# A change to a kernel

A Trainium2 kernel in Tile for eight cores. Each change is traced through the code before it is run; then its result is given, and at the end why.

## The inputs

From the reference program:

~~~python
kernel_name = 'mk_seq_postln_d1_jaxref_r4_1df04d'
~~~

The reference program's inputs, by name, type and shape, before any split over the cores:

~~~text
L0_attn_hidden: bfloat16 [8, 2048, 256]
L0_attn_Wk: bfloat16 [256, 256]
L0_attn_Wv: bfloat16 [256, 256]
L0_attn_Wr: bfloat16 [256, 256]
L0_attn_Wo: bfloat16 [256, 256]
L0_attn_time_decay: bfloat16 [256]
L0_attn_time_first: bfloat16 [256]
L0_attn_time_mix_key: bfloat16 [256]
L0_attn_time_mix_value: bfloat16 [256]
L0_attn_time_mix_receptance: bfloat16 [256]
L0_ffn_ln1_g: bfloat16 [256]
L0_ffn_ln1_b: bfloat16 [256]
L0_ffn_w1: bfloat16 [1024, 256]
L0_ffn_b1: bfloat16 [1024]
L0_ffn_ln2_g: bfloat16 [1024]
L0_ffn_ln2_b: bfloat16 [1024]
L0_ffn_w2: bfloat16 [256, 1024]
L0_ffn_b2: bfloat16 [256]
~~~

## The kernel

This version passes the check below.

~~~python
from concourse import mybir
from concourse.masks import make_identity
F32 = mybir.dt.float32
BF = mybir.dt.bfloat16
AF = mybir.ActivationFunctionType
OP = mybir.AluOpType
AX = mybir.AxisListType
ENG = mybir.EngineType
P = 128
T = 2048
D = 256
HF = 1024
C = 512
NCH = T // C
JT = C // P
EPS = 1e-5
NEG = -1e38
def input_shard_spec():
    return {"L0_attn_hidden": (("core_a", "core_b", "hbm"), None, None)}
def kernel(tc, ins, outs):
    nc = tc.nc
    out = outs[0]
    x = ins["L0_attn_hidden"]
    V, S, G, PE = nc.vector, nc.scalar, nc.gpsimd, nc.tensor
    from contextlib import ExitStack
    with ExitStack() as es:
        cst = es.enter_context(tc.sbuf_pool(name="cst", bufs=1))
        wk = es.enter_context(tc.sbuf_pool(name="wk", bufs=2))
        pp = es.enter_context(tc.psum_pool(name="pp", bufs=2))
        def ps(tag):
            return pp.tile([P, 512], F32, name=tag, tag=tag)
        every = [nc.dram_tensor(f"ev{c}", [8, P, JT * D], BF) for c in range(NCH)]
        cc = es.enter_context(
            tc.collective(replica_groups=[list(range(8))], shared_outs=[e[:, :, :] for e in every], sems=NCH)
        )
        es.enter_context(tc.manual_schedule(engines={ENG.Activation}))
        xt = []
        for c in range(NCH):
            t = cst.tile([P, JT, D], BF, name=f"xt{c}")
            nc.sync.dma_start(out=t[:], in_=x[0, c * C:(c + 1) * C, :].rearrange("(j p) d -> p j d", p=P))
            xt.append(t)
        wr_, wk_, wv_, wo_ = (cst.tile([P, 2, D], BF, name=n) for n in ("wr", "wk", "wv", "wo"))
        for t, n in ((wr_, "Wr"), (wk_, "Wk"), (wv_, "Wv")):
            nc.scalar.dma_start(out=t[:], in_=ins["L0_attn_" + n][:, :].rearrange("(k p) d -> p k d", p=P))
        vrow = cst.tile([38, P], BF, name="vrow")
        r0 = 0
        off = {}
        for n, k in (("attn_time_mix_receptance", 2), ("attn_time_mix_key", 2), ("attn_time_mix_value", 2),
                     ("attn_time_decay", 2), ("attn_time_first", 2), ("ffn_ln1_g", 2), ("ffn_ln1_b", 2),
                     ("ffn_b1", 8), ("ffn_ln2_g", 8), ("ffn_ln2_b", 8)):
            nc.gpsimd.dma_start(out=vrow[r0:r0 + k, :], in_=ins["L0_" + n][:].rearrange("(k p) -> k p", p=P))
            off[n] = r0
            r0 += k
        w1n = cst.tile([P, 8, D], BF, name="w1n")
        nc.sync.dma_start(out=w1n[:], in_=ins["L0_ffn_w1"][:, :].rearrange("(a p) d -> p a d", p=P))
        w2n = cst.tile([P, 2, HF], BF, name="w2n")
        nc.sync.dma_start(out=w2n[:], in_=ins["L0_ffn_w2"][:, :].rearrange("(a p) f -> p a f", p=P))
        nc.sync.dma_start(out=wo_[:], in_=ins["L0_attn_Wo"][:, :].rearrange("(k p) d -> p k d", p=P))
        b2b = cst.tile([P, D], BF, name="b2b")
        nc.sync.dma_start(out=b2b[:], in_=ins["L0_ffn_b2"][:].rearrange("(o d) -> o d", o=1).broadcast_to([P, D]))
        idb = cst.tile([P, P], BF, name="idb")
        make_identity(nc, idb[:])
        idf = cst.tile([P, P], F32, name="idf")
        V.tensor_copy(idf[:], idb[:])
        onesf = cst.tile([P, P], F32, name="onesf")
        V.memset(onesf[:], 1.0 / (HF * D))
        onesb = cst.tile([P, P], BF, name="onesb")
        V.memset(onesb[:], 1.0 / HF)
        mhalf = cst.tile([P, 16], F32, name="mhalf")
        V.memset(mhalf[:], -0.5)
        xT = cst.tile([P, 2, T + 1], BF, name="xT")
        V.memset(xT[:, :, 0:1], 0.0)
        mx = [cst.tile([P, T + 1], F32, name=f"mx{i}") for i in range(2)]
        den = [cst.tile([P, T + 1], BF, name=f"den{i}") for i in range(2)]
        num = [cst.tile([P, T + 1], BF, name=f"num{i}") for i in range(2)]
        for i in range(2):
            V.memset(mx[i][:, 0:1], NEG)
            V.memset(den[i][:, 0:1], 0.0)
            V.memset(num[i][:, 0:1], 0.0)
        pv = pp.tile([P, 38], BF, name="pv", tag="misc")
        PE.transpose(pv[:], vrow[:], idb[:38, :38])
        vec = cst.tile([P, 38], F32, name="vec")
        V.tensor_copy(vec[:], pv[:])
        vecb = cst.tile([P, 38], BF, name="vecb")
        V.tensor_copy(vecb[:], pv[:])
        def vcol(n, i):
            return vec[:, off[n] + i:off[n] + i + 1]
        def tload(c):
            p = pp.tile([P, 2, C], BF, name="ptr", tag="misc")
            for k in range(2):
                for j in range(JT):
                    PE.transpose(p[:, k, j * P:(j + 1) * P], xt[c][:, j, k * P:(k + 1) * P], idb[:])
            S.copy(xT[:, :, 1 + c * C:1 + (c + 1) * C], p[:])
        tload(0)
        omt = cst.tile([P, 6], F32, name="omt")
        V.tensor_scalar(omt[:], vec[:, 0:6], -1.0, 1.0, op0=OP.mult, op1=OP.add)
        mixw = {}
        for q, (n, t) in enumerate((("r", wr_), ("k", wk_), ("v", wv_))):
            a = cst.tile([P, 2, D], BF, name=f"wa_{n}")
            b = cst.tile([P, 2, D], BF, name=f"wb_{n}")
            for k in range(2):
                V.tensor_scalar(a[:, k, :], t[:, k, :], vec[:, 2 * q + k:2 * q + k + 1], None, op0=OP.mult)
                V.tensor_scalar(b[:, k, :], t[:, k, :], omt[:, 2 * q + k:2 * q + k + 1], None, op0=OP.mult)
            mixw[n] = (a, b)
        def proj(n, c, ct, tag):
            p = ps(tag)
            a, b = mixw[n]
            i = 0
            for w, o in ((a, 1), (b, 0)):
                for k in range(2):
                    PE.matmul(p[:], w[:, k, ct * P:(ct + 1) * P], xT[:, k, o + c * C:o + (c + 1) * C],
                              start=(i == 0), stop=(i == 3))
                    i += 1
            return p
        rg = [cst.tile([P, 2, C], BF, name=f"rg{c}") for c in range(NCH)]
        def gate(c):
            for ct in range(2):
                p = proj("r", c, ct, "misc")
                th = wk.tile([P, C], BF, name="th")
                S.activation(th[:], p[:], AF.Tanh, scale=0.5)
                G.tensor_scalar(rg[c][:, ct, :], th[:], 0.5, 0.5, op0=OP.mult, op1=OP.add)
        gate(0)
        tload(1)
        gate(1)
        td = cst.tile([P, 2], F32, name="td")
        o = off["attn_time_decay"]
        S.activation(td[:], vec[:, o:o + 2], AF.Exp)
        V.tensor_scalar(td[:], td[:], -1.0, None, op0=OP.mult)
        def tfc(ct):
            return vcol("attn_time_first", ct)
        def front(c, ct):
            st = {}
            k_ps = proj("k", c, ct, "k")
            v_ps = proj("v", c, ct, "misc")
            v = wk.tile([P, C], BF, name="v", bufs=4)
            S.copy(v[:], v_ps[:])
            o = c * C
            V.tensor_tensor_scan(mx[ct][:, 1 + o:1 + o + C], td[:, ct:ct + 1].to_broadcast([P, C]), k_ps[:],
                                 mx[ct][:, o:o + 1], op0=OP.add, op1=OP.max)
            w = wk.tile([P, C], F32, name="w")
            V.tensor_tensor(w[:], k_ps[:], mx[ct][:, o:o + C], op=OP.subtract)
            d2 = wk.tile([P, C], BF, name="d2")
            V.tensor_scalar(d2[:], w[:], td[:, ct:ct + 1], 0.0, op0=OP.subtract, op1=OP.min)
            m1 = wk.tile([P, C], BF, name="m1")
            V.tensor_scalar(m1[:], w[:], td[:, ct:ct + 1], 0.0, op0=OP.subtract, op1=OP.max)
            qa = wk.tile([P, C], BF, name="qa")
            V.tensor_scalar(qa[:], w[:], tfc(ct), 40.0, op0=OP.add, op1=OP.min)
            e2 = wk.tile([P, C], BF, name="e2")
            S.activation(e2[:], d2[:], AF.Exp)
            e1 = wk.tile([P, C], F32, name="e1")
            S.activation(e1[:], m1[:], AF.Exp, scale=-1.0)
            q = wk.tile([P, C], BF, name="q")
            S.activation(q[:], qa[:], AF.Exp)
            st.update(v=v, e2=e2, e1=e1, q=q)
            return st
        def mid(c, ct, st):
            o = c * C
            ev = wk.tile([P, C], BF, name="ev")
            G.tensor_tensor(ev[:], st["e2"][:], st["v"][:], op=OP.mult)
            V.tensor_tensor_scan(den[ct][:, 1 + o:1 + o + C], st["e1"][:], st["e2"][:], den[ct][:, o:o + 1],
                                 op0=OP.mult, op1=OP.add)
            dq = wk.tile([P, C], BF, name="dq")
            G.tensor_tensor(dq[:], den[ct][:, o:o + C], st["q"][:], op=OP.add)
            V.tensor_tensor_scan(num[ct][:, 1 + o:1 + o + C], st["e1"][:], ev[:], num[ct][:, o:o + 1],
                                 op0=OP.mult, op1=OP.add)
            qv = wk.tile([P, C], BF, name="qv")
            G.tensor_tensor(qv[:], st["q"][:], st["v"][:], op=OP.mult)
            nq = wk.tile([P, C], BF, name="nq")
            V.tensor_tensor(nq[:], qv[:], num[ct][:, o:o + C], op=OP.add)
            ld = wk.tile([P, C], F32, name="ld")
            S.activation(ld[:], dq[:], AF.Ln)
            rc = wk.tile([P, C], BF, name="rc")
            S.activation(rc[:], ld[:], AF.Exp, scale=-1.0)
            o1 = wk.tile([P, C], BF, name="o1")
            V.tensor_tensor(o1[:], nq[:], rc[:], op=OP.mult)
            rr = wk.tile([P, C], BF, name="rr", bufs=4)
            V.tensor_tensor(rr[:], o1[:], rg[c][:, ct, :], op=OP.mult)
            return rr
        def attn(c):
            sts = [front(c, ct) for ct in range(2)]
            return [mid(c, ct, sts[ct]) for ct in range(2)]
        def wo_ln(c, rrs):
            hn = cst.tile([P, JT, D], BF, name="hn", tag="hn", bufs=2)
            xc = cst.tile([P, JT, D], BF, name="xc", tag="xc", bufs=2)
            ph = pp.tile([P, 2, C], BF, name="ph", tag="misc")
            for h in range(2):
                p0 = ps("misc")
                mv = wk.tile([P, 2, 2], F32, name="mv")
                for jj in range(2):
                    j = 2 * h + jj
                    sl = p0[:, jj * D:(jj + 1) * D]
                    t0 = 1 + c * C + j * P
                    for k in range(2):
                        PE.matmul(sl[:, k * P:(k + 1) * P], xT[:, k, t0:t0 + P], idb[:], start=(k == 0),
                                  stop=False, skip_group_check=True)
                    for k in range(2):
                        PE.matmul(sl, rrs[k][:, j * P:(j + 1) * P], wo_[:, k, :], start=False, stop=(k == 1),
                                  skip_group_check=True)
                    bs = wk.tile([P, 6], F32, name="bs")
                    V.bn_stats(bs[:], sl)
                    V.bn_aggr(mv[:, jj, :], bs[:])
                va = wk.tile([P, 3, 2], F32, name="va")
                G.tensor_scalar(va[:, 0, :], mv[:, :, 1], 1.0 + EPS, EPS * EPS, op0=OP.mult, op1=OP.add)
                G.tensor_scalar(va[:, 1, :], mv[:, :, 1], 1.0, EPS, op0=OP.mult, op1=OP.add)
                rs = wk.tile([P, 3, 2], F32, name="rs")
                G.tensor_tensor(rs[:, 0:2, :], va[:, 0:2, :], mhalf[:, 0:4].rearrange("p (a b) -> p a b", a=2), op=OP.pow)
                G.tensor_tensor(va[:, 2, :], va[:, 0, :], rs[:, 0, :], op=OP.mult)
                G.tensor_tensor(rs[:, 2, :], va[:, 2, :], rs[:, 1, :], op=OP.mult)
                nb = wk.tile([P, 2], F32, name="nb")
                G.tensor_tensor(nb[:], mv[:, :, 0], rs[:, 0, :], op=OP.mult)
                G.tensor_scalar(nb[:], nb[:], -1.0, 0.0, op0=OP.mult, op1=OP.add)
                for jj in range(2):
                    j = 2 * h + jj
                    S.activation(hn[:, j, :], p0[:, jj * D:(jj + 1) * D], AF.Identity, bias=nb[:, jj:jj + 1],
                                 scale=rs[:, 0, jj:jj + 1])
                    for k in range(2):
                        PE.transpose(ph[:, k, j * P:(j + 1) * P], hn[:, j, k * P:(k + 1) * P], idb[:])
                    G.tensor_scalar(xc[:, j, :], hn[:, j, :], rs[:, 2, jj:jj + 1], 0.0, op0=OP.mult, op1=OP.add)
                    G.tensor_tensor(xc[:, j, :], xc[:, j, :], cd[:], op=OP.add)
            hT = cst.tile([P, 2, C], BF, name="hT", tag="hT", bufs=2)
            S.copy(hT[:], ph[:])
            return hT, xc
        def ffn(c, hT, xc):
            g = cst.tile([P, 8, C], BF, name="g", tag="g", bufs=2)
            for f in range(8):
                p = ps("f1")
                for k in range(2):
                    PE.matmul(p[:], w1T[:, k, f * P:(f + 1) * P], hT[:, k, :], start=(k == 0), stop=(k == 1))
                S.activation(g[:, f, :], p[:], AF.Gelu, bias=b1p[:, f:f + 1])
            y = cst.tile([P, JT, D], F32, name="y", tag="y", bufs=2)
            mv = wk.tile([P, JT, 2], F32, name="mv2")
            for j in range(JT):
                p = ps("f2")
                for f in range(8):
                    gs = g[:, f, j * P:(j + 1) * P]
                    PE.matmul(p[:, 0:D + 1], gs, w2c[:, f, :], start=(f == 0), stop=(f == 7), skip_group_check=True)
                    PE.matmul(p[:, 384:512], gs, gs, start=False, stop=(f == 7), skip_group_check=True)
                dg = wk.tile([P, P], F32, name="dg")
                ss = wk.tile([P, 3], F32, name="ss")
                V.scalar_tensor_tensor(dg[:], p[:, 384:512], HF * EPS, idf[:], op0=OP.add, op1=OP.mult,
                                       accum_out=ss[:, 0:1])
                V.tensor_scalar(ss[:, 1:2], p[:, D:D + 1], p[:, D:D + 1], -1.0 / HF, op0=OP.mult, op1=OP.mult)
                V.tensor_scalar(ss[:, 2:3], ss[:, 1:2], ss[:, 0:1], 0.1 * HF * EPS, op0=OP.add, op1=OP.max)
                c1 = wk.tile([P, 1], F32, name="c1")
                G.tensor_tensor(c1[:], ss[:, 2:3], mhalf[:, 0:1], op=OP.pow)
                V.scalar_tensor_tensor(y[:, j, :], p[:, 0:D], c1[:], xc[:, j, :], op0=OP.mult, op1=OP.add)
                bs = wk.tile([P, 6], F32, name="bs2")
                V.bn_stats(bs[:], y[:, j, :])
                V.bn_aggr(mv[:, j, :], bs[:])
            va = wk.tile([P, JT], F32, name="va2")
            G.tensor_scalar(va[:], mv[:, :, 1], 1.0, EPS, op0=OP.mult, op1=OP.add)
            rs = wk.tile([P, JT], F32, name="rs2")
            G.tensor_tensor(rs[:], va[:], mhalf[:, 0:JT], op=OP.pow)
            nb = wk.tile([P, JT], F32, name="nb2")
            G.tensor_tensor(nb[:], mv[:, :, 0], rs[:], op=OP.mult)
            G.tensor_scalar(nb[:], nb[:], -1.0, 0.0, op0=OP.mult, op1=OP.add)
            ob = cst.tile([P, JT * D], BF, name="ob", tag="ob", bufs=2)
            for j in range(JT):
                G.tensor_scalar(ob[:, j * D:(j + 1) * D], y[:, j, :], rs[:, j:j + 1], nb[:, j:j + 1],
                                op0=OP.mult, op1=OP.add)
            inc = cc.remote_dma_broadcast_einops(every[c][:, :, :], ob[:], remote_sem=cc.sems[c], repeat="R p f -> S R p f")
            return inc
        def store(c, inc):
            cc.wait_inc(cc.sems[c], inc, acquire=[every[c][:, :, :]])
            for r in range(8):
                nc.sync.dma_start(out=out[r, c * C:(c + 1) * C, :].rearrange("(j p) d -> p j d", p=P),
                                  in_=every[c][r, :, :].rearrange("p (j d) -> p j d", j=JT))
        S.preload_act_table_set("natural_log_exp_and_others")
        rr0 = attn(0)
        am = cst.tile([P, 2], F32, name="am")
        junk = wk.tile([P, 2048], BF, name="junk", tag="ta", bufs=1)
        S.activation(junk[:], w1n[:].rearrange("p a d -> p (a d)"), AF.Abs, accum_out=am[:, 0:1])
        S.activation(junk[:], w2n[:].rearrange("p a d -> p (a d)"), AF.Abs, accum_out=am[:, 1:2])
        pm = pp.tile([P, 2], F32, name="pm", tag="f2")
        PE.matmul(pm[:], onesf[:], am[:], start=True, stop=True)
        mean = cst.tile([P, 2], F32, name="mean")
        V.tensor_scalar(mean[:], pm[:], 1e-5, None, op0=OP.max)
        isc = cst.tile([P, 2], F32, name="isc")
        V.reciprocal(isc[:], mean[:])
        tern = []
        for i, w in enumerate((w1n, w2n)):
            a = wk.tile([P, 2048], BF, name="ta", bufs=1)
            b = wk.tile([P, 2048], BF, name="tb", bufs=1)
            wf = w[:].rearrange("p a d -> p (a d)")
            V.tensor_scalar(a[:], wf, isc[:, i:i + 1], 0.5, op0=OP.mult, op1=OP.is_gt)
            V.tensor_scalar(b[:], wf, isc[:, i:i + 1], -0.5, op0=OP.mult, op1=OP.is_lt)
            t = cst.tile([P, 2048], BF, name=f"tern{i}")
            V.tensor_tensor(t[:], a[:], b[:], op=OP.subtract)
            tern.append(t)
        w1r = cst.tile([P, 2, HF], BF, name="w1r")
        for k in range(2):
            p = pp.tile([P, HF], BF, name="pw", tag="f1")
            for a in range(8):
                PE.transpose(p[:, a * P:(a + 1) * P], tern[0][:, a * D + k * P:a * D + (k + 1) * P], idb[:])
            V.tensor_copy(w1r[:, k, :], p[:])
        w2r = cst.tile([P, 8, D], BF, name="w2r")
        for h in range(2):
            p = pp.tile([P, 4, D], BF, name="pw2", tag="f1")
            for a in range(4):
                f = 4 * h + a
                for k in range(2):
                    PE.transpose(p[:, a, k * P:(k + 1) * P], tern[1][:, k * HF + f * P:k * HF + (f + 1) * P], idb[:])
            V.tensor_copy(w2r[:, 4 * h:4 * h + 4, :], p[:])
        w1T = cst.tile([P, 2, HF], BF, name="w1T")
        gs1 = cst.tile([P, 2], F32, name="gs1")
        V.tensor_scalar(gs1[:], vec[:, off["ffn_ln1_g"]:off["ffn_ln1_g"] + 2], mean[:, 0:1], None, op0=OP.mult)
        for k in range(2):
            V.tensor_scalar(w1T[:, k, :], w1r[:, k, :], gs1[:, k:k + 1], None, op0=OP.mult)
        pb = pp.tile([P, 8], F32, name="pb", tag="f2")
        ob1 = off["ffn_ln1_b"]
        for f in range(8):
            for k in range(2):
                PE.matmul(pb[:, f:f + 1], w1r[:, k, f * P:(f + 1) * P], vecb[:, ob1 + k:ob1 + k + 1],
                          start=(k == 0), stop=(k == 1))
        b1p = cst.tile([P, 8], F32, name="b1p")
        V.scalar_tensor_tensor(b1p[:], pb[:], mean[:, 0:1], vec[:, off["ffn_b1"]:off["ffn_b1"] + 8],
                               op0=OP.mult, op1=OP.add)
        w2g = cst.tile([P, 8, D], BF, name="w2g")
        lb = cst.tile([P, 8, P], BF, name="lb")
        for f in range(8):
            G.tensor_scalar(w2g[:, f, :], w2r[:, f, :], vcol("ffn_ln2_g", f), 0.0, op0=OP.mult, op1=OP.add)
            G.tensor_copy(lb[:, f, :], vecb[:, off["ffn_ln2_b"] + f:off["ffn_ln2_b"] + f + 1].to_broadcast([P, P]))
        pc = pp.tile([P, 2, D], F32, name="pc", tag="f2")
        for f in range(8):
            PE.matmul(pc[:, 0, :], onesb[:], w2g[:, f, :], start=(f == 0), stop=(f == 7), skip_group_check=True)
        for f in range(8):
            PE.matmul(pc[:, 1, :], lb[:, f, :], w2r[:, f, :], start=(f == 0), stop=(f == 7), skip_group_check=True)
        cd = cst.tile([P, D], F32, name="cd")
        V.scalar_tensor_tensor(cd[:], pc[:, 1, :], mean[:, 1:2], b2b[:], op0=OP.mult, op1=OP.add)
        m32 = cst.tile([P, 1], F32, name="m32")
        V.tensor_scalar(m32[:], mean[:, 1:2], float(HF) ** 0.5, None, op0=OP.mult)
        w2c = cst.tile([P, 8, D + 1], BF, name="w2c")
        V.memset(w2c[:, :, D:D + 1], 1.0)
        cb = cst.tile([P, D], F32, name="cb")
        V.tensor_copy(cb[:], pc[:, 0, :])
        for f in range(8):
            t = wk.tile([P, D], F32, name="wct")
            G.tensor_tensor(t[:], w2g[:, f, :], cb[:], op=OP.subtract)
            G.tensor_scalar(w2c[:, f, 0:D], t[:], m32[:], 0.0, op0=OP.mult, op1=OP.add)
        rr1 = attn(1)
        pend = wo_ln(0, rr0)
        rrs = {1: rr1}
        incs = []
        for c in range(2, NCH + 2):
            S.preload_act_table_set("gelu_and_others")
            if c < NCH:
                tload(c)
                gate(c)
            incs.append(ffn(c - 2, *pend))
            if c < NCH:
                S.preload_act_table_set("natural_log_exp_and_others")
                rrs[c] = attn(c)
            if c - 1 < NCH:
                pend = wo_ln(c - 1, rrs[c - 1])
        for c in range(NCH):
            store(c, incs[c])
~~~

## The check

Each version is built for the chip and then run in the instruction-level simulator with its race detector on. The run must end, and the outputs must be finite and agree with the reference within bounds. A version can fail by a data race, a semaphore race, a deadlock, NaN or inf, wrong values, a read of memory that it has not written, or a refusal by the build. The simulator fills memory that was never written with NaN and refuses most reads of bytes that still belong to an earlier tile. Tile gives a tile its slot at its first write; tiles of one tag take their slots in the order in which the code first writes them, while other ready work may be reordered; a deadlock over slots is found when the kernel is built.

## Change 1, to the kernel above

~~~diff
--- before.py
+++ after.py
@@ -34,68 +34,95 @@
             tc.collective(replica_groups=[list(range(8))], shared_outs=[e[:, :, :] for e in every], sems=NCH)
         )
         es.enter_context(tc.manual_schedule(engines={ENG.Activation}))
-        xt = []
-        for c in range(NCH):
-            t = cst.tile([P, JT, D], BF, name=f"xt{c}")
-            nc.sync.dma_start(out=t[:], in_=x[0, c * C:(c + 1) * C, :].rearrange("(j p) d -> p j d", p=P))
-            xt.append(t)
+        def row(n, k):
+            return ins["L0_" + n][:].rearrange("(k p) -> k p", p=P)
+        xt = [cst.tile([P, JT, D], BF, name=f"xt{c}") for c in range(NCH)]
+        def ldx(c):
+            nc.sync.dma_start(out=xt[c][:], in_=x[0, c * C:(c + 1) * C, :].rearrange("(j p) d -> p j d", p=P))
+        idb = cst.tile([P, P], BF, name="idb")
+        make_identity(nc, idb[:])
         wr_, wk_, wv_, wo_ = (cst.tile([P, 2, D], BF, name=n) for n in ("wr", "wk", "wv", "wo"))
-        for t, n in ((wr_, "Wr"), (wk_, "Wk"), (wv_, "Wv")):
-            nc.scalar.dma_start(out=t[:], in_=ins["L0_attn_" + n][:, :].rearrange("(k p) d -> p k d", p=P))
-        vrow = cst.tile([38, P], BF, name="vrow")
+        def ldw(eng, t, n):
+            eng.dma_start(out=t[:], in_=ins["L0_attn_" + n][:, :].rearrange("(k p) d -> p k d", p=P))
+        vra = cst.tile([10, P], BF, name="vra")
+        vrb = cst.tile([28, P], BF, name="vrb")
+        off = {}
         r0 = 0
-        off = {}
         for n, k in (("attn_time_mix_receptance", 2), ("attn_time_mix_key", 2), ("attn_time_mix_value", 2),
-                     ("attn_time_decay", 2), ("attn_time_first", 2), ("ffn_ln1_g", 2), ("ffn_ln1_b", 2),
-                     ("ffn_b1", 8), ("ffn_ln2_g", 8), ("ffn_ln2_b", 8)):
-            nc.gpsimd.dma_start(out=vrow[r0:r0 + k, :], in_=ins["L0_" + n][:].rearrange("(k p) -> k p", p=P))
+                     ("attn_time_decay", 2), ("attn_time_first", 2)):
             off[n] = r0
+            r0 += k
+        def ldv(eng, n):
+            eng.dma_start(out=vra[off[n]:off[n] + 2, :], in_=row(n, 2))
+        ldx(0)
+        ldw(nc.scalar, wk_, "Wk")
+        ldv(nc.scalar, "attn_time_mix_key")
+        ldv(nc.sync, "attn_time_mix_value")
+        ldv(nc.sync, "attn_time_mix_receptance")
+        ldv(nc.scalar, "attn_time_decay")
+        ldv(nc.scalar, "attn_time_first")
+        ldw(nc.scalar, wv_, "Wv")
+        ldw(nc.sync, wr_, "Wr")
+        ldx(1)
+        r0 = 0
+        for n, k in (("ffn_ln1_g", 2), ("ffn_ln1_b", 2), ("ffn_b1", 8), ("ffn_ln2_g", 8), ("ffn_ln2_b", 8)):
+            nc.gpsimd.dma_start(out=vrb[r0:r0 + k, :], in_=row(n, k))
+            off[n] = 10 + r0
             r0 += k
         w1n = cst.tile([P, 8, D], BF, name="w1n")
         nc.sync.dma_start(out=w1n[:], in_=ins["L0_ffn_w1"][:, :].rearrange("(a p) d -> p a d", p=P))
         w2n = cst.tile([P, 2, HF], BF, name="w2n")
         nc.sync.dma_start(out=w2n[:], in_=ins["L0_ffn_w2"][:, :].rearrange("(a p) f -> p a f", p=P))
-        nc.sync.dma_start(out=wo_[:], in_=ins["L0_attn_Wo"][:, :].rearrange("(k p) d -> p k d", p=P))
+        ldw(nc.sync, wo_, "Wo")
+        ldx(2)
+        ldx(3)
         b2b = cst.tile([P, D], BF, name="b2b")
         nc.sync.dma_start(out=b2b[:], in_=ins["L0_ffn_b2"][:].rearrange("(o d) -> o d", o=1).broadcast_to([P, D]))
-        idb = cst.tile([P, P], BF, name="idb")
-        make_identity(nc, idb[:])
         idf = cst.tile([P, P], F32, name="idf")
         V.tensor_copy(idf[:], idb[:])
+        nib = cst.tile([P, P], BF, name="nib")
+        V.tensor_scalar(nib[:], idb[:], -1.0, None, op0=OP.mult)
+        mhalf = cst.tile([P, JT], F32, name="mhalf")
+        V.memset(mhalf[:], -0.5)
         onesf = cst.tile([P, P], F32, name="onesf")
         V.memset(onesf[:], 1.0 / (HF * D))
         onesb = cst.tile([P, P], BF, name="onesb")
         V.memset(onesb[:], 1.0 / HF)
-        mhalf = cst.tile([P, 16], F32, name="mhalf")
-        V.memset(mhalf[:], -0.5)
         xT = cst.tile([P, 2, T + 1], BF, name="xT")
         V.memset(xT[:, :, 0:1], 0.0)
-        mx = [cst.tile([P, T + 1], F32, name=f"mx{i}") for i in range(2)]
+        mx = [cst.tile([P, T + 1], BF, name=f"mx{i}") for i in range(2)]
         den = [cst.tile([P, T + 1], BF, name=f"den{i}") for i in range(2)]
         num = [cst.tile([P, T + 1], BF, name=f"num{i}") for i in range(2)]
         for i in range(2):
-            V.memset(mx[i][:, 0:1], NEG)
             V.memset(den[i][:, 0:1], 0.0)
             V.memset(num[i][:, 0:1], 0.0)
-        pv = pp.tile([P, 38], BF, name="pv", tag="misc")
-        PE.transpose(pv[:], vrow[:], idb[:38, :38])
-        vec = cst.tile([P, 38], F32, name="vec")
-        V.tensor_copy(vec[:], pv[:])
-        vecb = cst.tile([P, 38], BF, name="vecb")
-        V.tensor_copy(vecb[:], pv[:])
-        def vcol(n, i):
-            return vec[:, off[n] + i:off[n] + i + 1]
-        def tload(c):
+        def tload(c, dve=False):
             p = pp.tile([P, 2, C], BF, name="ptr", tag="misc")
             for k in range(2):
                 for j in range(JT):
                     PE.transpose(p[:, k, j * P:(j + 1) * P], xt[c][:, j, k * P:(k + 1) * P], idb[:])
-            S.copy(xT[:, :, 1 + c * C:1 + (c + 1) * C], p[:])
-        tload(0)
+            dst = xT[:, :, 1 + c * C:1 + (c + 1) * C]
+            if dve:
+                V.tensor_copy(dst, p[:])
+            else:
+                S.copy(dst, p[:])
+        tload(0, dve=True)
+        vec = cst.tile([P, 38], F32, name="vec")
+        vecb = cst.tile([P, 38], BF, name="vecb")
+        pva = pp.tile([P, 10], BF, name="pva", tag="misc")
+        PE.transpose(pva[:], vra[:], idb[:10, :10])
+        V.tensor_copy(vec[:, 0:10], pva[:])
+        def vcol(n, i):
+            return vec[:, off[n] + i:off[n] + i + 1]
         omt = cst.tile([P, 6], F32, name="omt")
         V.tensor_scalar(omt[:], vec[:, 0:6], -1.0, 1.0, op0=OP.mult, op1=OP.add)
+        mtf = cst.tile([P, 2], F32, name="mtf")
+        V.tensor_scalar(mtf[:], vec[:, 8:10], 0.0, None, op0=OP.min)
+        td = cst.tile([P, 2], F32, name="td")
+        S.activation(td[:], vec[:, 6:8], AF.Exp)
+        V.tensor_scalar(td[:], td[:], -1.0, None, op0=OP.mult)
         mixw = {}
-        for q, (n, t) in enumerate((("r", wr_), ("k", wk_), ("v", wv_))):
+        for n, q, t in (("k", 1, wk_), ("v", 2, wv_), ("r", 0, wr_)):
             a = cst.tile([P, 2, D], BF, name=f"wa_{n}")
             b = cst.tile([P, 2, D], BF, name=f"wb_{n}")
             for k in range(2):
@@ -119,73 +146,62 @@
                 th = wk.tile([P, C], BF, name="th")
                 S.activation(th[:], p[:], AF.Tanh, scale=0.5)
                 G.tensor_scalar(rg[c][:, ct, :], th[:], 0.5, 0.5, op0=OP.mult, op1=OP.add)
-        gate(0)
-        tload(1)
-        gate(1)
-        td = cst.tile([P, 2], F32, name="td")
-        o = off["attn_time_decay"]
-        S.activation(td[:], vec[:, o:o + 2], AF.Exp)
-        V.tensor_scalar(td[:], td[:], -1.0, None, op0=OP.mult)
-        def tfc(ct):
-            return vcol("attn_time_first", ct)
         def front(c, ct):
-            st = {}
+            o = c * C
+            prev, cur = mx[ct][:, o:o + C], mx[ct][:, 1 + o:1 + o + C]
             k_ps = proj("k", c, ct, "k")
+            V.tensor_tensor_scan(cur, td[:, ct:ct + 1].to_broadcast([P, C]), k_ps[:],
+                                 mx[ct][:, o:o + 1] if c else NEG, op0=OP.add, op1=OP.max)
+            if c == 0:
+                V.tensor_scalar(mx[ct][:, 0:1], mx[ct][:, 1:2], mtf[:, ct:ct + 1], None, op0=OP.add)
+            PE.matmul(k_ps[:], nib[:], prev, start=False, stop=True, skip_group_check=True)
+            a = wk.tile([P, C], BF, name="a", bufs=4)
+            V.tensor_tensor(a[:], prev, cur, op=OP.subtract)
+            qa = wk.tile([P, C], BF, name="qa", bufs=4)
+            V.tensor_scalar(qa[:], k_ps[:], vcol("attn_time_first", ct), 40.0, op0=OP.add, op1=OP.min)
+            PE.matmul(k_ps[:], idb[:], a[:], start=False, stop=True, skip_group_check=True)
             v_ps = proj("v", c, ct, "misc")
             v = wk.tile([P, C], BF, name="v", bufs=4)
             S.copy(v[:], v_ps[:])
+            return dict(k=k_ps, a=a, qa=qa, v=v)
+        def exps(c, ct, st):
             o = c * C
-            V.tensor_tensor_scan(mx[ct][:, 1 + o:1 + o + C], td[:, ct:ct + 1].to_broadcast([P, C]), k_ps[:],
-                                 mx[ct][:, o:o + 1], op0=OP.add, op1=OP.max)
-            w = wk.tile([P, C], F32, name="w")
-            V.tensor_tensor(w[:], k_ps[:], mx[ct][:, o:o + C], op=OP.subtract)
-            d2 = wk.tile([P, C], BF, name="d2")
-            V.tensor_scalar(d2[:], w[:], td[:, ct:ct + 1], 0.0, op0=OP.subtract, op1=OP.min)
-            m1 = wk.tile([P, C], BF, name="m1")
-            V.tensor_scalar(m1[:], w[:], td[:, ct:ct + 1], 0.0, op0=OP.subtract, op1=OP.max)
-            qa = wk.tile([P, C], BF, name="qa")
-            V.tensor_scalar(qa[:], w[:], tfc(ct), 40.0, op0=OP.add, op1=OP.min)
             e2 = wk.tile([P, C], BF, name="e2")
-            S.activation(e2[:], d2[:], AF.Exp)
+            S.activation(e2[:], st["k"][:], AF.Exp)
             e1 = wk.tile([P, C], F32, name="e1")
-            S.activation(e1[:], m1[:], AF.Exp, scale=-1.0)
+            S.activation(e1[:], st["a"][:], AF.Exp, bias=td[:, ct:ct + 1])
             q = wk.tile([P, C], BF, name="q")
-            S.activation(q[:], qa[:], AF.Exp)
-            st.update(v=v, e2=e2, e1=e1, q=q)
-            return st
+            S.activation(q[:], st["qa"][:], AF.Exp)
+            ev = wk.tile([P, C], BF, name="ev")
+            G.tensor_tensor(ev[:], e2[:], st["v"][:], op=OP.mult)
+            V.tensor_tensor_scan(den[ct][:, 1 + o:1 + o + C], e1[:], e2[:], den[ct][:, o:o + 1],
+                                 op0=OP.mult, op1=OP.add)
+            dq = wk.tile([P, C], BF, name="dq")
+            G.tensor_tensor(dq[:], den[ct][:, o:o + C], q[:], op=OP.add)
+            V.tensor_tensor_scan(num[ct][:, 1 + o:1 + o + C], e1[:], ev[:], num[ct][:, o:o + 1],
+                                 op0=OP.mult, op1=OP.add)
+            qv = wk.tile([P, C], BF, name="qv")
+            G.tensor_tensor(qv[:], q[:], st["v"][:], op=OP.mult)
+            st.update(dq=dq, qv=qv)
         def mid(c, ct, st):
             o = c * C
-            ev = wk.tile([P, C], BF, name="ev")
-            G.tensor_tensor(ev[:], st["e2"][:], st["v"][:], op=OP.mult)
-            V.tensor_tensor_scan(den[ct][:, 1 + o:1 + o + C], st["e1"][:], st["e2"][:], den[ct][:, o:o + 1],
-                                 op0=OP.mult, op1=OP.add)
-            dq = wk.tile([P, C], BF, name="dq")
-            G.tensor_tensor(dq[:], den[ct][:, o:o + C], st["q"][:], op=OP.add)
-            V.tensor_tensor_scan(num[ct][:, 1 + o:1 + o + C], st["e1"][:], ev[:], num[ct][:, o:o + 1],
-                                 op0=OP.mult, op1=OP.add)
-            qv = wk.tile([P, C], BF, name="qv")
-            G.tensor_tensor(qv[:], st["q"][:], st["v"][:], op=OP.mult)
-            nq = wk.tile([P, C], BF, name="nq")
-            V.tensor_tensor(nq[:], qv[:], num[ct][:, o:o + C], op=OP.add)
             ld = wk.tile([P, C], F32, name="ld")
-            S.activation(ld[:], dq[:], AF.Ln)
+            S.activation(ld[:], st["dq"][:], AF.Ln)
             rc = wk.tile([P, C], BF, name="rc")
             S.activation(rc[:], ld[:], AF.Exp, scale=-1.0)
-            o1 = wk.tile([P, C], BF, name="o1")
-            V.tensor_tensor(o1[:], nq[:], rc[:], op=OP.mult)
+            nq = wk.tile([P, C], BF, name="nq")
+            V.tensor_tensor(nq[:], st["qv"][:], num[ct][:, o:o + C], op=OP.add)
+            rr0 = wk.tile([P, C], BF, name="rr0")
+            V.tensor_tensor(rr0[:], nq[:], rg[c][:, ct, :], op=OP.mult)
             rr = wk.tile([P, C], BF, name="rr", bufs=4)
-            V.tensor_tensor(rr[:], o1[:], rg[c][:, ct, :], op=OP.mult)
-            return rr
-        def attn(c):
-            sts = [front(c, ct) for ct in range(2)]
-            return [mid(c, ct, sts[ct]) for ct in range(2)]
-        def wo_ln(c, rrs):
-            hn = cst.tile([P, JT, D], BF, name="hn", tag="hn", bufs=2)
-            xc = cst.tile([P, JT, D], BF, name="xc", tag="xc", bufs=2)
-            ph = pp.tile([P, 2, C], BF, name="ph", tag="misc")
+            V.tensor_tensor(rr[:], rr0[:], rc[:], op=OP.mult)
+            st["rr"] = rr
+        C0 = EPS * EPS / (1.0 + EPS)
+        def wo_a(c, sts):
+            p0s = []
+            mv = wk.tile([P, JT, 2], F32, name="mv")
             for h in range(2):
-                p0 = ps("misc")
-                mv = wk.tile([P, 2, 2], F32, name="mv")
+                p0 = ps("f1")
                 for jj in range(2):
                     j = 2 * h + jj
                     sl = p0[:, jj * D:(jj + 1) * D]
@@ -194,66 +210,76 @@
                         PE.matmul(sl[:, k * P:(k + 1) * P], xT[:, k, t0:t0 + P], idb[:], start=(k == 0),
                                   stop=False, skip_group_check=True)
                     for k in range(2):
-                        PE.matmul(sl, rrs[k][:, j * P:(j + 1) * P], wo_[:, k, :], start=False, stop=(k == 1),
+                        PE.matmul(sl, sts[k]["rr"][:, j * P:(j + 1) * P], wo_[:, k, :], start=False, stop=(k == 1),
                                   skip_group_check=True)
                     bs = wk.tile([P, 6], F32, name="bs")
                     V.bn_stats(bs[:], sl)
-                    V.bn_aggr(mv[:, jj, :], bs[:])
-                va = wk.tile([P, 3, 2], F32, name="va")
-                G.tensor_scalar(va[:, 0, :], mv[:, :, 1], 1.0 + EPS, EPS * EPS, op0=OP.mult, op1=OP.add)
-                G.tensor_scalar(va[:, 1, :], mv[:, :, 1], 1.0, EPS, op0=OP.mult, op1=OP.add)
-                rs = wk.tile([P, 3, 2], F32, name="rs")
-                G.tensor_tensor(rs[:, 0:2, :], va[:, 0:2, :], mhalf[:, 0:4].rearrange("p (a b) -> p a b", a=2), op=OP.pow)
-                G.tensor_tensor(va[:, 2, :], va[:, 0, :], rs[:, 0, :], op=OP.mult)
-                G.tensor_tensor(rs[:, 2, :], va[:, 2, :], rs[:, 1, :], op=OP.mult)
-                nb = wk.tile([P, 2], F32, name="nb")
-                G.tensor_tensor(nb[:], mv[:, :, 0], rs[:, 0, :], op=OP.mult)
-                G.tensor_scalar(nb[:], nb[:], -1.0, 0.0, op0=OP.mult, op1=OP.add)
-                for jj in range(2):
-                    j = 2 * h + jj
-                    S.activation(hn[:, j, :], p0[:, jj * D:(jj + 1) * D], AF.Identity, bias=nb[:, jj:jj + 1],
-                                 scale=rs[:, 0, jj:jj + 1])
-                    for k in range(2):
-                        PE.transpose(ph[:, k, j * P:(j + 1) * P], hn[:, j, k * P:(k + 1) * P], idb[:])
-                    G.tensor_scalar(xc[:, j, :], hn[:, j, :], rs[:, 2, jj:jj + 1], 0.0, op0=OP.mult, op1=OP.add)
-                    G.tensor_tensor(xc[:, j, :], xc[:, j, :], cd[:], op=OP.add)
+                    V.bn_aggr(mv[:, j, :], bs[:])
+                p0s.append(p0)
+            va = wk.tile([P, 2, JT], F32, name="va")
+            V.tensor_scalar(va[:, 0, :], mv[:, :, 1], C0, None, op0=OP.add)
+            a1 = wk.tile([P, JT], F32, name="a1")
+            G.tensor_tensor(a1[:], va[:, 0, :], mhalf[:], op=OP.pow)
+            nb = wk.tile([P, JT], F32, name="nb")
+            V.scalar_tensor_tensor(nb[:], mv[:, :, 0], -1.0, a1[:], op0=OP.mult, op1=OP.mult)
+            V.tensor_scalar(va[:, 1, :], mv[:, :, 1], EPS, None, op0=OP.add)
+            r1 = wk.tile([P, JT], F32, name="r1")
+            G.tensor_tensor(r1[:], va[:, 1, :], mhalf[:], op=OP.pow)
+            t = wk.tile([P, JT], F32, name="rt")
+            V.tensor_tensor(t[:], va[:, 0, :], a1[:], op=OP.mult)
+            ra = wk.tile([P, JT], F32, name="ra")
+            V.tensor_tensor(ra[:], t[:], r1[:], op=OP.mult)
+            return p0s, a1, nb, ra
+        def wo_b(c, p0s, a1, nb, ra):
+            hn = cst.tile([P, JT, D], BF, name="hn", tag="hn", bufs=2)
+            xc = cst.tile([P, JT, D], BF, name="xc", tag="xc", bufs=2)
             hT = cst.tile([P, 2, C], BF, name="hT", tag="hT", bufs=2)
+            for j in range(JT):
+                S.activation(hn[:, j, :], p0s[j // 2][:, (j % 2) * D:(j % 2 + 1) * D], AF.Identity,
+                             bias=nb[:, j:j + 1], scale=a1[:, j:j + 1])
+            ph = pp.tile([P, 2, C], BF, name="ph", tag="f1")
+            for j in range(JT):
+                for k in range(2):
+                    PE.transpose(ph[:, k, j * P:(j + 1) * P], hn[:, j, k * P:(k + 1) * P], idb[:])
+                G.tensor_scalar(xc[:, j, :], hn[:, j, :], ra[:, j:j + 1], 0.0, op0=OP.mult, op1=OP.add)
+                G.tensor_tensor(xc[:, j, :], xc[:, j, :], cd[:], op=OP.add)
             S.copy(hT[:], ph[:])
             return hT, xc
-        def ffn(c, hT, xc):
+        def ffn1(c, hT):
             g = cst.tile([P, 8, C], BF, name="g", tag="g", bufs=2)
             for f in range(8):
                 p = ps("f1")
                 for k in range(2):
                     PE.matmul(p[:], w1T[:, k, f * P:(f + 1) * P], hT[:, k, :], start=(k == 0), stop=(k == 1))
                 S.activation(g[:, f, :], p[:], AF.Gelu, bias=b1p[:, f:f + 1])
-            y = cst.tile([P, JT, D], F32, name="y", tag="y", bufs=2)
+            return g
+        def ffn2(c, g, xc):
+            y = cst.tile([P, JT, D], BF, name="y", tag="y", bufs=2)
             mv = wk.tile([P, JT, 2], F32, name="mv2")
             for j in range(JT):
                 p = ps("f2")
                 for f in range(8):
                     gs = g[:, f, j * P:(j + 1) * P]
-                    PE.matmul(p[:, 0:D + 1], gs, w2c[:, f, :], start=(f == 0), stop=(f == 7), skip_group_check=True)
+                    PE.matmul(p[:, 0:D + 2], gs, w2c[:, f, :], start=(f == 0), stop=(f == 7), skip_group_check=True)
                     PE.matmul(p[:, 384:512], gs, gs, start=False, stop=(f == 7), skip_group_check=True)
                 dg = wk.tile([P, P], F32, name="dg")
                 ss = wk.tile([P, 3], F32, name="ss")
                 V.scalar_tensor_tensor(dg[:], p[:, 384:512], HF * EPS, idf[:], op0=OP.add, op1=OP.mult,
                                        accum_out=ss[:, 0:1])
-                V.tensor_scalar(ss[:, 1:2], p[:, D:D + 1], p[:, D:D + 1], -1.0 / HF, op0=OP.mult, op1=OP.mult)
-                V.tensor_scalar(ss[:, 2:3], ss[:, 1:2], ss[:, 0:1], 0.1 * HF * EPS, op0=OP.add, op1=OP.max)
+                V.scalar_tensor_tensor(ss[:, 1:2], p[:, D:D + 1], p[:, D + 1:D + 2], ss[:, 0:1], op0=OP.mult, op1=OP.add)
+                V.tensor_scalar(ss[:, 2:3], ss[:, 1:2], 0.1 * HF * EPS, None, op0=OP.max)
                 c1 = wk.tile([P, 1], F32, name="c1")
                 G.tensor_tensor(c1[:], ss[:, 2:3], mhalf[:, 0:1], op=OP.pow)
                 V.scalar_tensor_tensor(y[:, j, :], p[:, 0:D], c1[:], xc[:, j, :], op0=OP.mult, op1=OP.add)
                 bs = wk.tile([P, 6], F32, name="bs2")
                 V.bn_stats(bs[:], y[:, j, :])
                 V.bn_aggr(mv[:, j, :], bs[:])
+            rs = wk.tile([P, JT], F32, name="rs2")
             va = wk.tile([P, JT], F32, name="va2")
-            G.tensor_scalar(va[:], mv[:, :, 1], 1.0, EPS, op0=OP.mult, op1=OP.add)
-            rs = wk.tile([P, JT], F32, name="rs2")
-            G.tensor_tensor(rs[:], va[:], mhalf[:, 0:JT], op=OP.pow)
+            V.tensor_scalar(va[:], mv[:, :, 1], EPS, None, op0=OP.add)
+            G.tensor_tensor(rs[:], va[:], mhalf[:], op=OP.pow)
             nb = wk.tile([P, JT], F32, name="nb2")
-            G.tensor_tensor(nb[:], mv[:, :, 0], rs[:], op=OP.mult)
-            G.tensor_scalar(nb[:], nb[:], -1.0, 0.0, op0=OP.mult, op1=OP.add)
+            V.scalar_tensor_tensor(nb[:], mv[:, :, 0], -1.0, rs[:], op0=OP.mult, op1=OP.mult)
             ob = cst.tile([P, JT * D], BF, name="ob", tag="ob", bufs=2)
             for j in range(JT):
                 G.tensor_scalar(ob[:, j * D:(j + 1) * D], y[:, j, :], rs[:, j:j + 1], nb[:, j:j + 1],
@@ -265,45 +291,78 @@
             for r in range(8):
                 nc.sync.dma_start(out=out[r, c * C:(c + 1) * C, :].rearrange("(j p) d -> p j d", p=P),
                                   in_=every[c][r, :, :].rearrange("p (j d) -> p j d", j=JT))
+        st = {}
+        def fronts(c):
+            st[c] = [front(c, ct) for ct in range(2)]
+        def expss(c):
+            for ct in range(2):
+                exps(c, ct, st[c][ct])
+        def mids(c):
+            for ct in range(2):
+                mid(c, ct, st[c][ct])
+        S.preload_act_table_set("exp_and_others")
+        fronts(0)
+        gate(0)
+        expss(0)
+        tload(1, dve=True)
+        gate(1)
         S.preload_act_table_set("natural_log_exp_and_others")
-        rr0 = attn(0)
+        mids(0)
+        fronts(1)
         am = cst.tile([P, 2], F32, name="am")
         junk = wk.tile([P, 2048], BF, name="junk", tag="ta", bufs=1)
         S.activation(junk[:], w1n[:].rearrange("p a d -> p (a d)"), AF.Abs, accum_out=am[:, 0:1])
         S.activation(junk[:], w2n[:].rearrange("p a d -> p (a d)"), AF.Abs, accum_out=am[:, 1:2])
+        wo0 = wo_a(0, st[0])
+        pvb = pp.tile([P, 28], BF, name="pvb", tag="f2")
+        PE.transpose(pvb[:], vrb[:], idb[:28, :28])
+        V.tensor_copy(vec[:, 10:38], pvb[:])
+        V.tensor_copy(vecb[:, 10:38], pvb[:])
         pm = pp.tile([P, 2], F32, name="pm", tag="f2")
         PE.matmul(pm[:], onesf[:], am[:], start=True, stop=True)
         mean = cst.tile([P, 2], F32, name="mean")
         V.tensor_scalar(mean[:], pm[:], 1e-5, None, op0=OP.max)
         isc = cst.tile([P, 2], F32, name="isc")
         V.reciprocal(isc[:], mean[:])
-        tern = []
+        cmp_ = []
         for i, w in enumerate((w1n, w2n)):
-            a = wk.tile([P, 2048], BF, name="ta", bufs=1)
-            b = wk.tile([P, 2048], BF, name="tb", bufs=1)
             wf = w[:].rearrange("p a d -> p (a d)")
+            a = cst.tile([P, 2048], BF, name="cpa", tag=f"cpa{i}")
             V.tensor_scalar(a[:], wf, isc[:, i:i + 1], 0.5, op0=OP.mult, op1=OP.is_gt)
+            b = cst.tile([P, 2048], BF, name="cpb", tag=f"cpb{i}")
             V.tensor_scalar(b[:], wf, isc[:, i:i + 1], -0.5, op0=OP.mult, op1=OP.is_lt)
-            t = cst.tile([P, 2048], BF, name=f"tern{i}")
-            V.tensor_tensor(t[:], a[:], b[:], op=OP.subtract)
-            tern.append(t)
+            cmp_.append((a, b))
+        def tern_t(i, dst, src):
+            a, b = cmp_[i]
+            PE.matmul(dst, a[:, src:src + P], idb[:], start=False, stop=False, skip_group_check=True)
+            PE.matmul(dst, b[:, src:src + P], nib[:], start=False, stop=True, skip_group_check=True)
         w1r = cst.tile([P, 2, HF], BF, name="w1r")
+        w2r = cst.tile([P, 8, D], BF, name="w2r")
+        zb = cst.tile([P, 512], BF, name="zb")
+        V.memset(zb[:], 0.0)
+        def evac(dst, p, i):
+            if i % 2:
+                V.tensor_copy(dst, p)
+            else:
+                S.copy(dst, p)
         for k in range(2):
-            p = pp.tile([P, HF], BF, name="pw", tag="f1")
-            for a in range(8):
-                PE.transpose(p[:, a * P:(a + 1) * P], tern[0][:, a * D + k * P:a * D + (k + 1) * P], idb[:])
-            V.tensor_copy(w1r[:, k, :], p[:])
-        w2r = cst.tile([P, 8, D], BF, name="w2r")
-        for h in range(2):
-            p = pp.tile([P, 4, D], BF, name="pw2", tag="f1")
-            for a in range(4):
-                f = 4 * h + a
+            for h in range(2):
+                p = ps("f2")
+                PE.matmul(p[:], idb[:], zb[:], start=True, stop=True, skip_group_check=True)
+                for a in range(4):
+                    tern_t(0, p[:, a * P:(a + 1) * P], (4 * h + a) * D + k * P)
+                evac(w1r[:, k, h * 512:(h + 1) * 512], p[:], k + h)
+        for h in range(4):
+            p = ps("f2")
+            PE.matmul(p[:], idb[:], zb[:], start=True, stop=True, skip_group_check=True)
+            for a in range(2):
                 for k in range(2):
-                    PE.transpose(p[:, a, k * P:(k + 1) * P], tern[1][:, k * HF + f * P:k * HF + (f + 1) * P], idb[:])
-            V.tensor_copy(w2r[:, 4 * h:4 * h + 4, :], p[:])
+                    tern_t(1, p[:, a * D + k * P:a * D + (k + 1) * P], k * HF + (2 * h + a) * P)
+            evac(w2r[:, 2 * h:2 * h + 2, :].rearrange("p a d -> p (a d)"), p[:], h)
         w1T = cst.tile([P, 2, HF], BF, name="w1T")
         gs1 = cst.tile([P, 2], F32, name="gs1")
-        V.tensor_scalar(gs1[:], vec[:, off["ffn_ln1_g"]:off["ffn_ln1_g"] + 2], mean[:, 0:1], None, op0=OP.mult)
+        V.tensor_scalar(gs1[:], vec[:, off["ffn_ln1_g"]:off["ffn_ln1_g"] + 2], mean[:, 0:1], (1.0 + EPS) ** -0.5,
+                        op0=OP.mult, op1=OP.mult)
         for k in range(2):
             V.tensor_scalar(w1T[:, k, :], w1r[:, k, :], gs1[:, k:k + 1], None, op0=OP.mult)
         pb = pp.tile([P, 8], F32, name="pb", tag="f2")
@@ -315,42 +374,47 @@
         b1p = cst.tile([P, 8], F32, name="b1p")
         V.scalar_tensor_tensor(b1p[:], pb[:], mean[:, 0:1], vec[:, off["ffn_b1"]:off["ffn_b1"] + 8],
                                op0=OP.mult, op1=OP.add)
+        g32 = cst.tile([P, 8], F32, name="g32")
+        V.tensor_scalar(g32[:], vec[:, off["ffn_ln2_g"]:off["ffn_ln2_g"] + 8], mean[:, 1:2], float(HF) ** 0.5,
+                        op0=OP.mult, op1=OP.mult)
         w2g = cst.tile([P, 8, D], BF, name="w2g")
-        lb = cst.tile([P, 8, P], BF, name="lb")
         for f in range(8):
-            G.tensor_scalar(w2g[:, f, :], w2r[:, f, :], vcol("ffn_ln2_g", f), 0.0, op0=OP.mult, op1=OP.add)
-            G.tensor_copy(lb[:, f, :], vecb[:, off["ffn_ln2_b"] + f:off["ffn_ln2_b"] + f + 1].to_broadcast([P, P]))
+            G.tensor_scalar(w2g[:, f, :], w2r[:, f, :], g32[:, f:f + 1], 0.0, op0=OP.mult, op1=OP.add)
         pc = pp.tile([P, 2, D], F32, name="pc", tag="f2")
+        lb0 = off["ffn_ln2_b"]
+        for f in range(8):
+            PE.matmul(pc[:, 1, :], vecb[:, lb0 + f:lb0 + f + 1].to_broadcast([P, P]), w2r[:, f, :],
+                      start=(f == 0), stop=(f == 7), skip_group_check=True)
         for f in range(8):
             PE.matmul(pc[:, 0, :], onesb[:], w2g[:, f, :], start=(f == 0), stop=(f == 7), skip_group_check=True)
-        for f in range(8):
-            PE.matmul(pc[:, 1, :], lb[:, f, :], w2r[:, f, :], start=(f == 0), stop=(f == 7), skip_group_check=True)
-        cd = cst.tile([P, D], F32, name="cd")
+        cd = cst.tile([P, D], BF, name="cd")
         V.scalar_tensor_tensor(cd[:], pc[:, 1, :], mean[:, 1:2], b2b[:], op0=OP.mult, op1=OP.add)
-        m32 = cst.tile([P, 1], F32, name="m32")
-        V.tensor_scalar(m32[:], mean[:, 1:2], float(HF) ** 0.5, None, op0=OP.mult)
-        w2c = cst.tile([P, 8, D + 1], BF, name="w2c")
-        V.memset(w2c[:, :, D:D + 1], 1.0)
         cb = cst.tile([P, D], F32, name="cb")
         V.tensor_copy(cb[:], pc[:, 0, :])
+        w2c = cst.tile([P, 8, D + 2], BF, name="w2c")
+        V.memset(w2c[:, :, D:D + 1], float(HF) ** -0.5)
+        V.memset(w2c[:, :, D + 1:D + 2], -float(HF) ** -0.5)
         for f in range(8):
-            t = wk.tile([P, D], F32, name="wct")
-            G.tensor_tensor(t[:], w2g[:, f, :], cb[:], op=OP.subtract)
-            G.tensor_scalar(w2c[:, f, 0:D], t[:], m32[:], 0.0, op0=OP.mult, op1=OP.add)
-        rr1 = attn(1)
-        pend = wo_ln(0, rr0)
-        rrs = {1: rr1}
+            G.tensor_tensor(w2c[:, f, 0:D], w2g[:, f, :], cb[:], op=OP.subtract)
         incs = []
-        for c in range(2, NCH + 2):
+        expss(1)
+        hx = {0: wo_b(0, *wo0)}
+        mids(1)
+        for c in range(1, NCH):
+            wo = wo_a(c, st[c])
             S.preload_act_table_set("gelu_and_others")
-            if c < NCH:
-                tload(c)
-                gate(c)
-            incs.append(ffn(c - 2, *pend))
-            if c < NCH:
+            if c + 1 < NCH:
+                tload(c + 1)
+                gate(c + 1)
+                fronts(c + 1)
+            hx[c] = wo_b(c, *wo)
+            done = (0, 1) if c == 1 else (c,)
+            gs = [ffn1(d, hx[d][0]) for d in done]
+            if c + 1 < NCH:
                 S.preload_act_table_set("natural_log_exp_and_others")
-                rrs[c] = attn(c)
-            if c - 1 < NCH:
-                pend = wo_ln(c - 1, rrs[c - 1])
+                expss(c + 1)
+            incs += [ffn2(d, g, hx[d][1]) for d, g in zip(done, gs)]
+            if c + 1 < NCH:
+                mids(c + 1)
         for c in range(NCH):
             store(c, incs[c])
~~~

### Trace

1. Hunks in order.
- Loads: `xt`, `idb` and the weights move. `vrow[38]` becomes `vra[10]` and `vrb[28]`.
- Constants: adds `nib`, `mhalf` shrinks to `[P, JT]`, `mx` becomes BF with its NEG memsets gone.
- Head: `tload` may evacuate on V; `vec` is filled in two parts; `mtf` and `td` come early; the `mixw` order changes.
- `front`/`exps`/`mid`: `k_ps` (tag "k") is read, then accumulated into twice.
- `wo_a`/`wo_b`: `p0` and `ph` move from "misc" to "f1"; the LN algebra is rewritten.
- `ffn1`/`ffn2`: `w2c` has D+2 columns, `y` is BF.
- Weight preparation: ternary transposes by matmul, on "f2"; `g32`, a broadcast stationary operand, a scaled `w2g`.
- Main loop reordered.

2. Split vectors. The `off` values are 0, 2, 4, 6, 8, then 10, 12, 14, 22, 30. `vec[:, 0:10]` is copied from `pva` before `omt` (0:6), `td` (6:8) and `mtf` (8:10). Columns 10:38 of `vec` and `vecb` come from `pvb`, ahead of `gs1`, `pb`, `b1p` and `g32`. The last column read is 30+7=37. In `mixw`, q=1, 2, 0 match key 2:4, value 4:6, receptance 0:2. Every read has a writer.

3. Is `mx[:, 0:1]` read unwritten? At c=0 the scan starts from the immediate NEG, and writes columns 1..512. Then `V.tensor_scalar(mx[ct][:, 0:1], mx[ct][:, 1:2], mtf...)` fills column 0, and only after that come the matmul and subtract that read `prev` = 0:512. For c=1 the scan's initial is column 512, written by chunk 0, and `prev` is 512:1024. The last chunk writes 1537..2048 of a width of 2049.

4. The algebra in `k_ps`. Four projection matmuls leave k with the bits set. The scan reads k. `nib` times `prev` with `start=False` adds, giving k-prev; `qa` reads that; `idb` times `a` gives k-cur, which `e2` exponentiates. `e1` is exp(prev-cur+td). The old `d2` was min(k-prev-td, 0), which equals k-max(prev+td, k), the same value. Column 0: prev = k0+min(tf,0), so qa = tf-min(tf,0) ≥ 0, den is 0, dq = q ≥ about 1, and Ln is finite. nq = q*v, so the ratio is v, as before.

5. Does BF in `mx` drift? The scan's recurrence across a chunk is carried inside one instruction, and `e2` and `e1` share the same rounded `a`, so a rounding of `a` changes the common scale. Its effect lasts only for the decay horizon, at relative 2^-9 of |a|. This is of the size of the BF roundings already in `e2`, `q` and `den`. The bound itself is not printed.

6. PSUM slots: "misc", "k", "f1", "f2" with two each fill 8 banks. "k": `fronts(0)` takes both, `expss(0)` reads both before `fronts(1)`; `expss(1)` precedes `fronts(2)`, and likewise `expss(2)` precedes `fronts(3)`. "f1": `wo_a(0)` holds both until `wo_b(0)`; weight preparation between them uses only "f2". In `wo_b`, `ph` is first written after the `hn` activations that free the first `p0`, and those come earlier on S. `wo_a(1)` follows `ph`'s `S.copy`. "misc": each tile is evacuated by its own following line. No cycle appears.

7. S is held in program order. S work in order: td Exp, `v` copies, Tanh, Exp, Tanh, Ln/Exp, `v` copies, Abs, `evac` copies, Exp, Identity, `hT`, Ln. Does any wait on later S work? `evac` needs `isc`, from `am`, from Abs: earlier. `hn` of `wo_b(0)` needs `a1`, from `rr`, from `mids(0)`: earlier. In the loop, Gelu into `g` for chunk 2 needs `ffn2(0)`, which has no S instruction. At c=3, `g`'s slot needs `ffn2(1)`, already written in the code. Table sets: Ln lies under the natural-log set each time, Gelu under gelu.

8. SBUF rotations. `a`, `qa`, `v`, `rr` have 4 buffers, and two chunks are alive at most. `dq` and `qv` have 2, written by `exps` and read by `mid` before the next `exps`. `xc` and `hT` for chunks 0 and 1 are alive together with 2 buffers; chunk 2's come after `ffn2(1)`. `cpa`/`cpb` take 16 KiB in place of `tern` plus `tb` at 12 KiB, while `mx` saves about 8 KiB and `y` saves 4 KiB; growth is not a concern.

9. Ternary transposes. `PE.matmul(p[:], idb[:], zb[:], start=True...)` zeroes the bank and sets all bits; the rest add a^T and then -b^T. w1: src (4h+a)*256+k*128 goes to `w1r[:, k, h*512+a*128]`. w2: src k*1024+(2h+a)*128 goes to `w2r[:, 2h+a, k*128]`. Both match the old indices; the middle trip h=2 covers f=4,5. Values -1, 0, 1 are exact.

10. The bank rule in `pc`. The two groups are sequential, both with `start` at f=0. The second start clears bits but not data, as the Trainium skill's PSUM page states, so the finished `pc[:, 1, :]` survives. In `wo_a`, jj=1's start comes after jj=0's last accumulation, so the same holds; TensorE writes land in issue order by that page.

11. LN and FFN factors. a1 = (var+C0)^-1/2 is sqrt(1+EPS) times the old factor, and `gs1` carries (1+EPS)^-0.5. `ra` = sqrt(var+C0)*(var+EPS)^-1/2, so hn*ra is the plain normalised value. `g32` puts mean*32 into `w2g`, so `cb` is scaled alike and `w2c = w2g - cb` matches the old product. Columns D and D+1 hold 1/32 and -1/32, exact in BF: their product gives -S²/1024, added to `ss[:, 0:1]`. 258 columns end below 384.

12. Operands. Does any V instruction take two PSUM tensors? `ss[:, 1:2]` has one PSUM tensor, a PSUM pointer scalar and an SBUF tensor; the PSUM page exempts pointer scalars. GpSimd lines touch only SBUF: `mv`, `va`, `hn`, `w2g`, `cb`. The broadcast `vecb` as stationary operand has step 0, inside the column-step range the TensorE page gives for fast weight load. Whether the builder accepts a float `initial` or that broadcast is not shown; nothing printed contradicts either.

13. Communication. `done` is (0, 1), (2,), (3,), so `incs` has four entries in chunk order and `store` waits on `cc.sems[c]` with its own. The broadcast and wait lines are unchanged.

14. Weighing. No certain fault was found. The riskiest new access is column 0 of `mx`, closed by the `if c == 0` write ahead of the `nib` matmul. What remains is builder acceptance of the broadcast weights, and the extra BF rounding. The forecast is a pass.

Verdict before the run: it passes the check (chance of passing: 83 in 100).

### Result

The version passed the check.

## Why change 1 passed

A near version deadlocked:

~~~text
concourse.bass_interp.DeadlockException: Deadlock detected!
Tile f1_783 (needed by I-784, InstMatmult from kernel.py::248) is waiting for a slot of tag 'f1' (without tag= or offset=, a tile's tag is its name) of pool 'pp' (bufs=2); all of that tag's slots are held by f1_677, f1_692.
If the tiles on a line above must be live at the same time, raise bufs= for their tag or give some of them another tag.
Core 0, ins I-785, InstMatmult from kernel.py::248 deadlocked waiting for instruction I-784, InstMatmult from kernel.py::248 to start in instruction I-785
[cut]
~~~

From that version to this one (the hunks that bear on the fault; 3 others are left out):

~~~diff
--- before.py
+++ after.py
@@ -390,26 +399,22 @@
         incs = []
         expss(1)
-        h0 = wo_b(0, *wo0)
+        hx = {0: wo_b(0, *wo0)}
         mids(1)
-        wo = wo_a(1, st[1])
-        hx = h0
-        for c in range(2, NCH + 1):
+        for c in range(1, NCH):
+            wo = wo_a(c, st[c])
             S.preload_act_table_set("gelu_and_others")
-            if c < NCH:
-                tload(c)
-                gate(c)
-                fronts(c)
-            g = ffn1(c - 2, hx[0])
-            if c < NCH:
+            if c + 1 < NCH:
+                tload(c + 1)
+                gate(c + 1)
+                fronts(c + 1)
+            hx[c] = wo_b(c, *wo)
+            done = (0, 1) if c == 1 else (c,)
+            gs = [ffn1(d, hx[d][0]) for d in done]
+            if c + 1 < NCH:
                 S.preload_act_table_set("natural_log_exp_and_others")
-                expss(c)
-            nx = wo_b(c - 1, *wo)
-            incs.append(ffn2(c - 2, g, hx[1]))
-            hx = nx
-            if c < NCH:
-                mids(c)
-                wo = wo_a(c, st[c])
-        g = ffn1(NCH - 1, hx[0])
-        incs.append(ffn2(NCH - 1, g, hx[1]))
+                expss(c + 1)
+            incs += [ffn2(d, g, hx[d][1]) for d, g in zip(done, gs)]
+            if c + 1 < NCH:
+                mids(c + 1)
         for c in range(NCH):
             store(c, incs[c])
~~~

The likeliest break was tag "f1", which has two slots and three users: the `p0` pair of `wo_a`, `ph` in `wo_b`, and `p` in `ffn1`. `wo_a` keeps both slots until the Identity activations in `wo_b` have read the pair. No other "f1" tile may therefore have its first write coded between `wo_a(c)` and `wo_b(c)` if the pair's readers are queued behind work that needs that tile.

In the loop `hx[c] = wo_b(c, *wo)` stands before `gs = [ffn1(d, hx[d][0]) for d in done]`. Between `wo_a` and `wo_b` only `tload`, `gate` and `fronts` write PSUM tiles, on "misc" and "k". For chunk 0 the weight preparation in between uses "f2".

The near version coded `wo = wo_a(1, st[1])`, then `g = ffn1(c - 2, hx[0])`, and only later `nx = wo_b(c - 1, *wo)`. Its message says `f1_783` waits while `f1_677` and `f1_692` hold all of the tag. They lie 15 numbers apart, as the printed `wo_a` spaces its `p0` pair (one `p0`, two `bs` tiles and twelve instructions), and the next first write on the tag in the near version's order is that of an `ffn1` tile. The pair's readers on Activation, kept in code order by `manual_schedule`, stood behind Gelus that needed that very slot.

The deciding rule, from the message and the stated slot rule: a tile waits for a slot of its tag, and slots go in code order of first writes. The three hunks left out are not printed.

On a chip. No chip run of this version is shown, and a pass in the simulator leaves that open.

The trace in hindsight. The forecast was right. Step 6 decided it, but only in part: it followed "f1" for chunk 0 and up to `wo_a(1)`, then wrote "No cycle appears" without placing `ffn1` after `wo_b` inside the loop, which is the order that the near version lacked. Its eight banks recount: four tags by two slots.

Step 12 is false in one item: "GpSimd lines touch only SBUF: `mv`". No GpSimd line reads `mv` any more; all its reads are on Vector.

Step 5 rested on an unprinted bound. Step 12 left two builder doubts, the float `initial` and the broadcast stationary operand. The pass settles all three for the checker.

To carry over. When a change moves tiles that outlive their helper onto another PSUM tag, list every first write on that tag between the producer and the last reader in code order, loop trips included. With all slots held, one such write closes a cycle if the readers are queued behind it.
